# A change to a kernel

A Trainium2 kernel in raw Bass. Each change is traced through the code before it is run; then its result is given, and at the end why.

## The inputs

The reference program's inputs, by name, type and shape:

~~~text
L0_attn_x: float32 [8, 1024, 128]
L0_attn_Qw: float32 [128, 128]
L0_attn_Kw: float32 [128, 128]
L0_attn_Vw: float32 [128, 128]
L0_ffn_Wg: float32 [16, 128]
L0_ffn_bias_corr: float32 [16]
L0_ffn_W1: float32 [16, 64, 128]
L0_ffn_W2: float32 [16, 128, 64]
L0_ffn_Ws1: float32 [128, 128]
L0_ffn_Ws2: float32 [128, 128]
~~~

## The kernel

This version passes the check below. Parts that the changes do not touch are left out, as marked.

~~~python
from contextlib import ExitStack
import concourse.bass as bass
from concourse import mybir
F32 = mybir.dt.float32
F32R = mybir.dt.float32r
BF16 = mybir.dt.bfloat16
I32 = mybir.dt.int32
ALU = mybir.AluOpType
ACT = mybir.ActivationFunctionType
AX = mybir.AxisListType
P = 128
LN_EPS = 1e-5
# ... lines 13 to 21 left out
class FfnSems:
    def __init__(self, sem, tag):
# ... lines 24 to 26 left out
        self.shift_done = sem(tag + "shift_done")
        self.xn_done = sem(tag + "xn_done")
        self.xnT_done = sem(tag + "xnT_done")
        self.xf_done = sem(tag + "xf_done")
        self.xhi_done = sem(tag + "xhi_done")
        self.xlo_done = sem(tag + "xlo_done")
        self.lg_done = sem(tag + "lg_done")
        self.sig_done = sem(tag + "sig_done")
        self.route = sem(tag + "route")
# ... lines 36 to 44 stand in the diff
        self.oT_copied = sem(tag + "oT_copied")
        self.oTr_done = sem(tag + "oTr_done")
        self.res_done = sem(tag + "res_done")
class AttentionSems:
    def __init__(self, sem):
        self.stat = sem("a_stat")
        self.var_done = sem("a_var_done")
# ... lines 52 to 69 left out
def macaron_kernel(nc, x, Qw, Kw, Vw, Wg, bias_corr, W1, W2, Ws1, Ws2, out):
    B, S, D = x.shape
    E, I, _ = W1.shape
    NT = B * S // P
    TG = 4
    GT = TG * P
    NG = NT // TG
# ... lines 77 to 96 stand in the diff
        def sem(name):
            return ctx.enter_context(nc.semaphore(name))
        x_sb = sb("x_sb", [P, NT + PADT, D])
        w_raw = sb("w_raw", [P, 2 * NCH * P])
        w1_raw = w_raw[:, 0:NCH * P].rearrange("p (c n) -> p c n", n=P)
        w2_raw = w_raw[:, NCH * P:].rearrange("p (c n) -> p c n", n=P)
        qk_raw = sb("qk_raw", [P, 2, D])
        wg_raw = sb("wg_raw", [E, D])
        w1_hi = sb("w1_hi", [P, NCH, P], F32R)
        w1_lo = sb("w1_lo", [P, NCH, P], F32R)
        w2_hi = sb("w2_hi", [P, NCH, D], F32R)
        w2_lo = sb("w2_lo", [P, NCH, D], F32R)
        wgT = sb("wgT", [P, E])
        qkT = sb("qkT", [P, 2, P])
        m_hi = sb("m_hi", [P, P], F32R)
        m_f = sb("m_f", [P, P])
        m_lo = sb("m_lo", [P, P], F32R)
        vw = sb("vw", [P, D])
        bias_bc = sb("bias_bc", [P, E])
        ident = sb("ident", [P, P])
        identb = sb("identb", [P, P], BF16)
        maskb = sb("maskb", [P, P], BF16)
        earlier = sb("earlier", [P, TG, N_GRP, N_GRP])
        tick = sb("tick", [P, 1])
        neg_half = sb("neg_half", [P, QT])
        bn = sb("bn", [P, QT, 6])
        mv = sb("mv", [P, QT, 2])
# ... lines 124 to 130 stand in the diff
        inv = sb("inv", [P, TG, E])
        inv_u = sb("inv_u", [P, TG, E])
        inv_w = sb("inv_w", [P, TG, E])
        root = sb("root", [P, TG, E])
        choice = sb("choice", [P, TG, E])
        pair_hi = sb("pair_hi", [P, TG * N_GRP, 2])
        pair_lo = sb("pair_lo", [P, TG * N_GRP, 2])
# ... lines 138 to 144 left out
        masked = sb("masked", [P, TG, E])
        cand = sb("cand", [P, TG, E + 4])
        top8 = sb("top8", [P, TG, 8])
        wanted = sb("wanted", [P, TG, 8])
        marked = sb("marked", [P, TG, E + 4])
        chosen = sb("chosen", [P, TG, E])
# ... lines 151 to 158 stand in the diff
        g_hi = shared_r[:, 0:RING * GT].rearrange("p (r n) -> p r n", r=RING)
        g_lo = shared_r[:, RING * GT:].rearrange("p (r n) -> p r n", r=RING)
        oT = sb("oT", [P, GT])
        zn = sb("zn", [P, UN, QT, D])
        z_hi = sb("z_hi", [P, UN, S], F32R)
        z_lo = sb("z_lo", [P, UN, S], F32R)
        q_hi = shared_r[:, 0:UN * S].rearrange("p (u n) -> p u n", u=UN)
        q_lo = shared_r[:, UN * S:2 * UN * S].rearrange("p (u n) -> p u n", u=UN)
        nmax = sb("nmax", [P, UN, QT])
        rsum = sb("rsum", [P, UN, QT])
        rinv = sb("rinv", [P, 2, QT // 2])
# ... lines 170 to 183 stand in the diff
        u_ps = psum[:, 7, :]
        x_in = [sem(f"x_in{g}") for g in range(4)]
        x_rest = sem("x_rest")
        w1_in, w2_in, small_in = sem("w1_in"), sem("w2_in"), sem("small_in")
        const_done, self_done = sem("const_done"), sem("const_self")
        wt_done, wt_hi, wt_free = sem("wt_done"), sem("wt_hi"), sem("wt_free")
        m_done, m_copied, m_hi_done, m_ready = sem("m_done"), sem("m_copied"), sem("m_hi_done"), sem("m_ready")
        stored = sem("stored")
        FF = [FfnSems(sem, "f0_"), FfnSems(sem, "f1_")]
        AT = AttentionSems(sem)
        def wait(eng, s, value):
            if not (isinstance(value, int) and value <= 0):
                eng.wait_ge(s, value)
        block = ctx.enter_context(nc.Block())
        @block.sync
        def _(sp):
            for g in range(2):
                sp.dma_start(x_sb[:, TG * g:TG * (g + 1), :], x_v[:, TG * g:TG * (g + 1), :]).then_inc(x_in[g], 16)
            w1_rows = W1.rearrange("e i h -> (e i) h").rearrange("(c p) h -> p c h", p=P)
            sp.dma_start(w1_raw[:, 0:NC, :], w1_rows).then_inc(w1_in, 16)
            sp.dma_start(w1_raw[:, NC, :], Ws1).then_inc(w1_in, 16)
# ... lines 205 to 223 stand in the diff
            nc.gpsimd.affine_select(out=maskb[:], in_=maskb[:], compare_op=ALU.is_ge, fill=MASKED, base=0,
                                    pattern=[[-1, P]], channel_multiplier=1).then_inc(const_done, 1)
            nc.gpsimd.affine_select(out=earlier[:], in_=earlier[:], compare_op=ALU.is_gt, fill=0.0, base=0,
                                    pattern=[[0, TG], [1, N_GRP], [-1, N_GRP]], channel_multiplier=0).then_inc(const_done, 1)
            nc.gpsimd.memset(x_sb[:, NT:NT + PADT, :], 0.0).then_inc(const_done, 1)
            def inv_std(S_, n, tiles, readers=None):
                pool.wait_ge(S_.var_done, n + 1)
                if readers:
                    wait(pool, readers, n)
                nc.gpsimd.tensor_tensor(rstd[:, 0:tiles], mv[:, 0:tiles, 1], neg_half[:, 0:tiles],
                                        ALU.pow).then_inc(S_.rstd_done, 1)
            def ffn(F):
                def norm_root(g):
                    pool.wait_ge(F.wsum_done, g + 1)
                    wait(pool, F.scw_done, g)
                    nc.gpsimd.tensor_tensor(wroot[:], wsum[:], neg_half[:, 0:TG], ALU.pow).then_inc(F.norm_done, 1)
                def lo_part(m, j):
                    pool.wait_ge(F.sq_done, m + 1)
                    nc.gpsimd.tensor_tensor(g_lo[:, j % RING, :], g_f[:, j % RING, :], g_hi[:, j % RING, :].bitcast(F32),
                                            ALU.subtract).then_inc(F.glo_done, 1)
                def body(i, last):
                    for u in range(UN):
                        g = i * UN + u
                        for c in range(NCH):
                            j = u * NCH + c
# ... lines 249 to 262 stand in the diff
                with pool.Fori(1, NG // UN - 1) as i:
                    body(i, False)
                body(NG // UN - 1, True)
            ffn(FF[0])
            with pool.Fori(0, B + 1) as n:
                inv_std(AT, n, QT)
            ffn(FF[1])
        @block.scalar
        def _(sc):
            copy = lambda o, i, scale=1.0: nc.scalar.activation(o, i, ACT.Copy, scale=scale)
            sc.dma_start(w2_raw[:, 0:NC, :].rearrange("h c (j i) -> h (c j) i", i=I),
                         W2.rearrange("e h i -> h e i")).then_inc(w2_in, 16)
            sc.dma_start(w2_raw[:, NC, :], Ws2).then_inc(w2_in, 16)
            sc.dma_start(wg_raw[:], Wg).then_inc(small_in, 16)
            sc.dma_start(bias_bc[:], bias_corr.rearrange("(a e) -> a e", a=1).broadcast_to([P, E])).then_inc(small_in, 16)
            sc.dma_start(qk_raw[:, 0, :], Qw).then_inc(small_in, 16)
            sc.dma_start(qk_raw[:, 1, :], Kw).then_inc(small_in, 16)
            sc.dma_start(vw[:], Vw).then_inc(small_in, 16)
            def normalise(F, g):
                sc.wait_ge(F.shift_done, g + 1)
                wait(sc, F.xnT_done, g)
                for t in range(TG):
                    ins = nc.scalar.activation(xn[:, t, :], x_sb[:, bass.ds(g * TG + t, 1), :].rearrange("p t d -> p (t d)"),
                                               ACT.Identity, bias=shift[:, t:t + 1], scale=rstd[:, t:t + 1])
                ins.then_inc(F.xn_done, 1)
            sc.wait_ge(const_done, 5)
            copy(identb[:], ident[:]).then_inc(m_copied, 1)
            normalise(FF[0], 0)
            for w in range(5):
                sc.wait_ge(wt_done, w + 1)
                src = up_ps[w % 2]
                if w < 2:
                    copy(w1_hi[:, 4 * w:4 * w + 4, :].rearrange("p c n -> p (c n)"), src).then_inc(wt_hi, 1)
                elif w < 4:
                    copy(w2_hi[:, 4 * (w - 2):4 * (w - 2) + 4, :].rearrange("p c n -> p (c n)"), src).then_inc(wt_hi, 1)
                else:
                    copy(w1_hi[:, NC, :], src[:, 0:P])
                    copy(w2_hi[:, NC, :], src[:, P:2 * P])
                    copy(qkT[:].rearrange("p c n -> p (c n)"), src[:, 2 * P:4 * P]).then_inc(wt_hi, 1)
# ... lines 302 to 334 stand in the diff
                        for c in range(NCH):
                            j = u * NCH + c
                            if c == 0 and not (first and u == 0):
                                oT_copy(g - 1, 1 - u)
# ... lines 339 to 358 stand in the diff
                with sc.Fori(1, NG // UN - 1) as i:
                    body(i, False, False)
                body(NG // UN - 1, False, True)
                oT_copy(NG - 1, (NG - 1) % UN)
            def attention():
                A = AT
                def z_hi_copy(b, u, half):
                    sc.wait_ge(A.t_done, 2 * b + half + 1)
                    copy(z_hi[:, u, half * 512:half * 512 + 512], misc_ps).then_inc(A.zhi_done, 1)
                def q_hi_copy(b, u, half):
                    sc.wait_ge(A.q_done, 2 * b + half + 1)
                    copy(q_hi[:, u, half * 512:half * 512 + 512], misc_ps).then_inc(A.qhi_done, 1)
                def uT_copy(b, half):
                    sc.wait_ge(A.u_done, 2 * b + half + 1)
                    wait(sc, A.out_done, 2 * (b - 1) + half + 1)
                    copy(uT[:, half, :], u_ps).then_inc(A.uT_done, 1)
                def exp(b, t, u):
                    m = QT * b + t
                    sc.wait_ge(A.max_done, m + 1)
                    wait(sc, A.tp_done, m + 1 - PR)
# ... lines 379 to 381 left out
                def pT_copy(b, t):
                    m = QT * b + t
                    half, q0 = t // HQ, (t % HQ) * P
                    sc.wait_ge(A.tp_done, m + 1)
                    if t % HQ == 0:
                        wait(sc, A.u_done, 2 * (b - 1) + half + 1)
# ... lines 388 to 425 left out
        def _(v):
            tt = nc.vector.tensor_tensor
# ... lines 428 to 432 left out
            v.wait_ge(FF[0].stat, n_const)
            def lo_parts(w):
                v.wait_ge(wt_hi, w + 1)
                src = up_ps[w % 2]
                if w < 2:
                    cs = slice(4 * w, 4 * w + 4)
                    flat = lambda a: a[:, cs, :].rearrange("p c n -> p (c n)")
                    tt(flat(w1_lo), src, f32(flat(w1_hi)), ALU.subtract).then_inc(wt_free, 1)
                elif w < 4:
                    cs = slice(4 * (w - 2), 4 * (w - 2) + 4)
                    flat = lambda a: a[:, cs, :].rearrange("p c n -> p (c n)")
                    tt(flat(w2_lo), src, f32(flat(w2_hi)), ALU.subtract).then_inc(wt_free, 1)
                elif w == 4:
                    tt(w1_lo[:, NC, :], src[:, 0:P], f32(w1_hi[:, NC, :]), ALU.subtract)
                    tt(w2_lo[:, NC, :], src[:, P:2 * P], f32(w2_hi[:, NC, :]), ALU.subtract).then_inc(wt_free, 1)
            def carry():
                nc.vector.memset(tick[:], 0.0)
            def norm_stats(S_, n, tile0, tiles):
                for t in range(tiles):
                    nc.vector.bn_stats(bn[:, t, :], x_sb[:, bass.ds(tile0 + t, 1), :].rearrange("p t d -> p (t d)")).then_inc(S_.stat, 1)
            def norm_mean(S_, n, tiles, base):
                v.wait_ge(S_.stat, base + n * (2 * tiles) + tiles)
                carry()
                for t in range(tiles):
                    nc.vector.bn_aggr(mv[:, t, :], bn[:, t, :]).then_inc(S_.stat, 1)
            def norm_eps(S_, n, tiles, base):
                v.wait_ge(S_.stat, base + (n + 1) * (2 * tiles))
                nc.vector.tensor_scalar(mv[:, 0:tiles, 1], mv[:, 0:tiles, 1], LN_EPS, None, ALU.add).then_inc(S_.var_done, 1)
            def norm_apply(S_, n, tile0, tiles, dst, done):
                v.wait_ge(S_.rstd_done, n + 1)
                for t in range(tiles):
                    ins = nc.vector.tensor_scalar(dst[:, t, :], x_sb[:, bass.ds(tile0 + t, 1), :].rearrange("p t d -> p (t d)"),
                                                  mv[:, t, 0:1], rstd[:, t:t + 1], ALU.subtract, ALU.mult)
                ins.then_inc(done, 1)
            F0 = FF[0]
            def ffn(F, phase):
                base = n_const if phase == 0 else 0
                STEPS = (2, 7, 4, 6, 4, 4, 5, 5, 1, 0)
                N_ROUTE = sum(STEPS)
                def norm_shift(g):
                    v.wait_ge(F.rstd_done, g + 1)
                    wait(v, F.xn_done, g)
                    nc.vector.scalar_tensor_tensor(shift[:], mv[:, 0:TG, 0], -1.0, rstd[:, 0:TG],
                                                   ALU.mult, ALU.mult).then_inc(F.shift_done, 1)
                def norm(g):
                    norm_stats(F, g, g * TG, TG)
                    wait(v, F.shift_done, g)
                    norm_mean(F, g, TG, base)
                    norm_eps(F, g, TG, base)
# ... lines 482 to 488 stand in the diff
                    def do(ins):
                        ins.then_inc(F.route, 1)
                        at[1] += 1
                    def settled():
                        v.wait_ge(F.route, at[0] + at[1])
                    newton = (lambda: do(nc.vector.scalar_tensor_tensor(inv_u[:], inv[:], -0.5, score, ALU.mult, ALU.mult)),
                              lambda: do(tt(inv_w[:], inv_u[:], inv[:], ALU.mult)),
                              lambda: do(nc.vector.scalar_tensor_tensor(inv[:], inv_w[:], 1.5, inv[:], ALU.add, ALU.mult)))
                    if part == 0:
                        v.wait_ge(F.sig_done, g + 1)
                        wait(v, F.scw_done, g)
# ... lines 500 to 559 left out
                    if part == 7:
# ... lines 561 to 563 left out
                        do(nc.vector.scalar_tensor_tensor(chosen[:], marked[:, :, 0:E], PICKED, score, ALU.is_ge, ALU.mult))
                        do(nc.vector.scalar_tensor_tensor(chosen_root[:], marked[:, :, 0:E], PICKED, root[:], ALU.is_ge, ALU.mult))
                    if part == 8:
                        settled()
                        do(nc.vector.tensor_reduce(wsum[:], chosen[:], AX.X, ALU.add))
                        settled()
                        nc.vector.tensor_scalar(wsum[:], wsum[:], ROUTE_EPS, 1.0 / ROUTE_SCALE,
# ... lines 571 to 592 stand in the diff
                    nc.vector.scalar_tensor_tensor(xs, tr_ps, 0.5, xs, ALU.mult, ALU.add).then_inc(F.res_done, 1)
# ... lines 594 to 620 stand in the diff
                else:
                    v.wait_ge(AT.fin_done, 2 * B)
                norm(0)
                if phase == 0:
                    v.wait_ge(x_in[1], 16)
                norm(1)
                if phase == 0:
                    for w in range(5):
# ... lines 629 to 644 stand in the diff
                body(0, True, False)
                with v.Fori(1, NG // UN - 1) as i:
                    body(i, False, False)
                body(NG // UN - 1, False, True)
                residual(NG - 1)
            def attention():
                A = AT
                def z_lo_part(b, u, half):
                    v.wait_ge(A.zhi_done, 2 * b + half + 1)
                    cs = slice(half * 512, half * 512 + 512)
                    tt(z_lo[:, u, cs], misc_ps, f32(z_hi[:, u, cs]), ALU.subtract).then_inc(A.zlo_done, 1)
                def q_lo_part(b, u, half):
                    v.wait_ge(A.qhi_done, 2 * b + half + 1)
                    cs = slice(half * 512, half * 512 + 512)
                    tt(q_lo[:, u, cs], misc_ps, f32(q_hi[:, u, cs]), ALU.subtract).then_inc(A.qlo_done, 1)
                def row_max(b, t, u):
                    v.wait_ge(A.sc_done, QT * b + t + 1)
                    nc.vector.tensor_reduce(nmax[:, u, t:t + 1], sc_ps[t % 2][:, 0:(t + 1) * P], AX.X, ALU.max,
                                            negate=True).then_inc(A.max_done, 1)
                def norm(b, u):
                    wait(v, A.u_done, 2 * (b - 1))
                    norm_stats(A, b, b * QT, QT)
                    norm_mean(A, b, QT, 0)
                    norm_eps(A, b, QT, 0)
                    norm_apply(A, b, b * QT, QT, zn[:, u], A.zn_done)
                def finish(b, u, half):
                    v.wait_ge(A.exp_done, QT * b + HQ * (half + 1))
                    nc.vector.reciprocal(rinv[:, half, :], rsum[:, u, half * HQ:(half + 1) * HQ]).then_inc(A.rinv_done, 1)
                    v.wait_ge(A.rinv_done, 2 * b + half + 1)
                    v.wait_ge(A.out_done, 2 * b + half + 1)
                    for t in range(HQ):
                        xs = x_sb[:, bass.ds(b * QT + half * HQ + t, 1), :].rearrange("p t d -> p (t d)")
                        ins = nc.vector.scalar_tensor_tensor(xs, misc_ps[:, t * P:(t + 1) * P], rinv[:, half, t:t + 1], xs,
                                                             ALU.mult, ALU.add)
                    ins.then_inc(A.fin_done, 1)
# ... lines 680 to 699 left out
                v.wait_ge(FF[0].res_done, NG)
# ... lines 701 to 713 left out
        def _(pe):
            mm = nc.tensor.matmul
            def split3(out_, l_hi, l_lo, r_hi, r_lo, start=True, stop=True):
                mm(out_, l_hi, r_hi, start=start, stop=False)
                mm(out_, l_hi, r_lo, start=False, stop=False)
                return mm(out_, l_lo, r_hi, start=False, stop=stop)
            pe.wait_ge(const_done, 5)
            pe.wait_ge(w1_in, 32)
            for w in range(6):
# ... lines 723 to 732 left out
                elif w < 4:
                    srcs = [w2_raw[:, 4 * (w - 2) + c, :] for c in range(4)]
                elif w == 4:
                    srcs = [w1_raw[:, NC, :], w2_raw[:, NC, :], qk_raw[:, 0, :], qk_raw[:, 1, :]]
                else:
                    srcs = []
                    nc.tensor.transpose(dst[:, 0:E], wg_raw[:], ident[0:E, 0:E]).then_inc(wt_done, 1)
                for c, src in enumerate(srcs):
                    ins = nc.tensor.transpose(dst[:, c * P:(c + 1) * P], src, ident[:])
# ... lines 742 to 748 stand in the diff
            def ffn(F):
# ... lines 750 to 780 stand in the diff
                        wait(pe, F.oT_copied, g - 1)
                    split3(o_ps[u], w2_hi[:, c, :], w2_lo[:, c, :], g_hi[:, j % RING, :], g_lo[:, j % RING, :],
                           start=(c == 0), stop=(c == NCH - 1)).then_inc(F.down_done, 1)
                def o_transpose(g, copied):
                    pe.wait_ge(F.oT_copied, g + 1)
                    pe.wait_ge(F.xf_done, copied)
                    wait(pe, F.res_done, g)
                    for t in range(TG):
                        ins = nc.tensor.transpose(tr_ps[:, t * P:(t + 1) * P], oT[:, t * P:(t + 1) * P], ident[:])
                    ins.then_inc(F.oTr_done, 1)
                def body(i, first, last):
                    for u in range(UN):
                        g = i * UN + u
                        for c in range(NCH):
# ... lines 795 to 825 stand in the diff
                    if half == 0:
                        pe.wait_ge(A.zn_done, b + 1)
                        wait(pe, A.fin_done, 2 * (b - 1))
                        wait(pe, A.qlo_done, 2 * b)
                    else:
                        pe.wait_ge(A.zlo_done, 2 * b + 1)
                    for t in range(HQ):
                        ins = nc.tensor.transpose(misc_ps[:, t * P:(t + 1) * P], zn[:, u, half * HQ + t, :], ident[:])
                    ins.then_inc(A.t_done, 1)
                def q_product(b, u, half):
# ... lines 836 to 840 left out
                    split3(misc_ps, m_hi[:], m_lo[:], z_hi[:, u, cs], z_lo[:, u, cs]).then_inc(A.q_done, 1)
                def score(b, t, u):
                    if t % HQ == 0:
                        pe.wait_ge(A.qlo_done, 2 * b + t // HQ + 1)
                    wait(pe, A.exp_done, QT * b + t - 1)
# ... lines 846 to 848 left out
                    for c0 in range(0, w, 512):
                        c1 = min(c0 + 512, w)
                        ins = split3(dst[:, c0:c1], q_hi[:, u, qs], q_lo[:, u, qs], z_hi[:, u, c0:c1], z_lo[:, u, c0:c1],
                                     stop=(c1 < w))
                    mm(dst[:, t * P:w], identb[:], maskb[:], start=False, stop=True).then_inc(A.sc_done, 1)
                def prob_transpose(b, t):
                    m = QT * b + t
                    pe.wait_ge(A.exp_done, m + 1)
                    wait(pe, A.pT_done, m)
                    for k in range(t + 1):
                        ins = nc.tensor.transpose(tp_ps[:, k * P:(k + 1) * P], prob[:, t % PR, k * P:(k + 1) * P], ident[:])
                    ins.then_inc(A.tp_done, 1)
                def mix(b, u, half, k0, k1):
                    last = (half + 1) * HQ
                    if k0 == 0:
                        pe.wait_ge(A.pT_done, QT * b + last)
                        wait(pe, A.uT_done, 2 * b + half)
                    for k in range(k0, k1):
                        q0 = max(0, k - half * HQ) * P
                        ins = mm(u_ps[:, q0:], zn[:, u, k, :], pT[half][:, k, q0:], start=(k == 0), stop=(k == last - 1))
                    if k1 == last:
                        ins.then_inc(A.u_done, 1)
                def values(b, half):
                    pe.wait_ge(A.uT_done, 2 * b + half + 1)
                    if half == 0:
                        wait(pe, A.qlo_done, min(2 * b + 4, 2 * B + 1) if isinstance(b, int) else 2 * b + 4)
                    else:
                        pe.wait_ge(A.fin_done, 2 * b + 1)
                    for t in range(HQ):
                        ins = mm(misc_ps[:, t * P:(t + 1) * P], uT[:, half, t * P:(t + 1) * P], vw[:], start=True, stop=True)
# ... lines 879 to 926 left out
def kernel(**inputs):
# ... lines 928 to 937 left out
    shape = inputs["L0_attn_x"].shape
# ... lines 939 to 942 left out
~~~

## The check

Each version is built for the chip and then run in the instruction-level simulator with its race detector on. The run must end, and the outputs must be finite and agree with the reference within bounds. A version can fail by a data race, a semaphore race, a deadlock, NaN or inf, wrong values, a read of memory that it has not written, or a refusal by the build. The simulator fills memory that was never written with NaN and refuses most reads of bytes that still belong to an earlier tile. The race detector takes semaphore waits and drains, with what follows from them, as order. Queue order serves between TensorE's matmuls and transposes, except in the row-tile case below; on another engine it does not order a compute instruction's write after an earlier compute instruction's read, whatever the distance. It also counts as data races, when nothing orders them, two engines on one PSUM bank and 32-partition quadrant, reads included; two matmuls from different row tiles of one tiling mode into one bank and quadrant; and two Pool instructions in which different Q7 cores both read or both write the same 16 partitions, the cores being counted from each operand's start partition. A wait on an engine's compute instruction covers its earlier compute instructions. Most reads of SBUF or PSUM bytes last written under another tensor's name are refused, padding included.

## Change 1, to the kernel above

~~~diff
--- before.py
+++ after.py
@@ -36,9 +36,12 @@
         self.wsum_done = sem(tag + "wsum_done")
         self.norm_done = sem(tag + "norm_done")
         self.scw_done = sem(tag + "scw_done")
+        self.scwT_done = sem(tag + "scwT_done")
+        self.wT_done = sem(tag + "wT_done")
+        self.w_stored = sem(tag + "w_stored")
+        self.w_loaded = sem(tag + "w_loaded")
         self.up_done = sem(tag + "up_done")
         self.s_done = sem(tag + "s_done")
-        self.sT_done = sem(tag + "sT_done")
         self.sq_done = sem(tag + "sq_done")
         self.glo_done = sem(tag + "glo_done")
         self.down_done = sem(tag + "down_done")
@@ -77,20 +80,19 @@
     F = E * I + Ws1.shape[0]
     NCH = F // P
     NC = E * I // P
-    TH = 3
-    FT = F // TH
-    NU = TG * TH
-    XE = F // I
     QT = S // P
     EG = E // N_GRP
     UN = 2
-    AHEAD = 3
+    AHEAD = 4
+    HB = 3
     RING = 6
+    PREP = 4
     PR = 4
     PADT = QT
-    assert D == P and Ws1.shape[0] == P and (NCH * UN) % RING == 0 and NG % UN == 0 and FT % P == 0
+    assert D == P and Ws1.shape[0] == P and NCH * UN % RING == 0 and NCH * UN % HB == 0 and NG % UN == 0 and PADT >= 2 * TG
     x_v = x.rearrange("b (t p) d -> p (b t) d", p=P)
     out_v = out.rearrange("b (t p) d -> p (b t) d", p=P)
+    scratch = nc.dram_tensor("scratch", [2, NG, E, GT], F32, kind="Internal").ap()
     with ExitStack() as ctx:
         def sb(name, shape, dt=F32):
             return ctx.enter_context(nc.sbuf_tensor(name, shape, dt))
@@ -124,7 +126,7 @@
         rstd = sb("rstd", [P, QT])
         shift = sb("shift", [P, TG])
         xn = sb("xn", [P, TG, D])
-        x_f = sb("x_f", [P, GT])
+        x_f = sb("x_f", [P, UN, GT])
         x_hi = sb("x_hi", [P, UN, GT], F32R)
         x_lo = sb("x_lo", [P, UN, GT], F32R)
         scores = sb("scores", [P, UN, TG, E])
@@ -151,8 +153,10 @@
         wsum = sb("wsum", [P, TG])
         chosen_root = sb("chosen_root", [P, TG, E])
         wroot = sb("wroot", [P, TG])
-        scw = sb("scw", [P, UN, TG, XE])
-        s_sb = sb("s_sb", [P, UN, TG, F])
+        scw = sb("scw", [P, TG, E])
+        wT = sb("wT", [E, GT])
+        wb = sb("wb", [P, UN, NC, GT])
+        s_sb = sb("s_sb", [P, HB, GT])
         shared = sb("shared", [P, PR * S])
         shared_r = sb("shared_r", [P, 2 * RING * GT], F32R)
         g_f = shared[:, 0:RING * GT].rearrange("p (r n) -> p r n", r=RING)
@@ -170,14 +174,14 @@
         prob = shared[:].rearrange("p (r n) -> p r n", r=PR)
         HQ = QT // 2
         pT = [w_raw[:, 0:HQ * HQ * P].rearrange("p (k q) -> p k q", k=HQ),
-              s_sb[:, 1].rearrange("p t f -> p (t f)")[:, 0:QT * HQ * P].rearrange("p (k q) -> p k q", k=QT)]
-        uT = sb("uT", [P, 2, HQ * P])
+              wb[:, 1].rearrange("p c n -> p (c n)")[:, 0:QT * HQ * P].rearrange("p (k q) -> p k q", k=QT)]
+        uT = s_sb[:, 0:2, :]
         psum = ctx.enter_context(nc.psum_tensor("psum", [P, 8, 512], F32))
-        up_ps = [psum[:, 0, :], psum[:, 1, :]]
-        sT_ps = [psum[:, 2, :], psum[:, 3, :]]
-        o_ps = [psum[:, 4, :], psum[:, 5, :]]
-        tr_ps = psum[:, 6, :]
-        lg_ps = psum[:, 7, :]
+        up_ps = [psum[:, b, :] for b in range(HB)]
+        o_ps = [psum[:, 3, :], psum[:, 4, :]]
+        tr_ps = psum[:, 5, :]
+        lg_ps = psum[:, 6, :]
+        wT_ps = psum[:, 7, :]
         sc_ps = [psum[:, 0:2, :].rearrange("p a n -> p (a n)"), psum[:, 2:4, :].rearrange("p a n -> p (a n)")]
         tp_ps = psum[:, 4:6, :].rearrange("p a n -> p (a n)")
         misc_ps = psum[:, 6, :]
@@ -205,19 +209,42 @@
             for g in range(2, 4):
                 sp.dma_start(x_sb[:, TG * g:TG * (g + 1), :], x_v[:, TG * g:TG * (g + 1), :]).then_inc(x_in[g], 16)
             sp.dma_start(x_sb[:, 4 * TG:NT, :], x_v[:, 4 * TG:NT, :]).then_inc(x_rest, 16)
-            def store(g):
-                sp.wait_ge(FF[1].res_done, g + 1)
-                sp.dma_start(out_v[:, bass.ds(g * TG, TG), :], x_sb[:, bass.ds(g * TG, TG), :]).then_inc(stored, 16)
-            with sp.Fori(0, NG) as g:
-                store(g)
+            def ffn(phase):
+                F = FF[phase]
+                def spread(n, u):
+                    sp.wait_ge(F.wT_done, n + 1)
+                    row = scratch[phase, bass.ds(n, 1)].rearrange("n e t -> (n e) t")
+                    sp.dma_start(row, wT[:]).then_inc(F.w_stored, 16)
+                    sp.wait_ge(F.w_stored, 16 * (n + 1))
+                    if not (isinstance(n, int) and n < 2):
+                        sp.wait_ge(F.s_done, NCH * (n - 1) + 1)
+                    for e in range(P // I):
+                        src = scratch[phase, bass.ds(n, 1)].rearrange("n (c e) t -> (n e) c t", e=P // I)[e:e + 1]
+                        sp.dma_start(wb[e * I:(e + 1) * I, u], src.broadcast_to([I, NC, GT])).then_inc(F.w_loaded, 16)
+                def store(g):
+                    sp.wait_ge(F.res_done, g + 1)
+                    sp.dma_start(out_v[:, bass.ds(g * TG, TG), :], x_sb[:, bass.ds(g * TG, TG), :]).then_inc(stored, 16)
+                for n in range(2 * UN):
+                    spread(n, n % UN)
+                    if phase == 1 and n == 2 * UN - 1:
+                        store(n - 3)
+                with sp.Fori(2, NG // UN) as i:
+                    for u in range(UN):
+                        spread(i * UN + u, u)
+                        if phase == 1:
+                            store(i * UN + u - 3)
+                if phase == 1:
+                    for g in range(NG - 3, NG):
+                        store(g)
+            ffn(0)
+            ffn(1)
             sp.wait_ge(stored, 16 * NG)
         @block.gpsimd
         def _(pool):
             nc.gpsimd.memset(ident[:], 0.0).then_inc(self_done, 1)
             nc.gpsimd.memset(maskb[:], 0.0).then_inc(self_done, 1)
             nc.gpsimd.memset(earlier[:], 1.0).then_inc(self_done, 1)
-            nc.gpsimd.memset(neg_half[:], -0.5)
-            nc.gpsimd.memset(scw[:], 1.0).then_inc(const_done, 1)
+            nc.gpsimd.memset(neg_half[:], -0.5).then_inc(const_done, 1)
             pool.wait_ge(self_done, 3)
             nc.gpsimd.affine_select(out=ident[:], in_=ident[:], compare_op=ALU.not_equal, fill=1.0, base=0,
                                     pattern=[[-1, P]], channel_multiplier=1).then_inc(const_done, 1)
@@ -249,14 +276,15 @@
                             if not (last and j + AHEAD >= UN * NCH):
                                 lo_part(i * (UN * NCH) + j + AHEAD, (j + AHEAD) % (UN * NCH))
                             if c == 2 and not last:
-                                inv_std(F, g + 3, TG, F.xn_done)
-                            if c == 7 and not last:
-                                norm_root(g + 2)
-                inv_std(F, 0, TG)
-                inv_std(F, 1, TG, F.xn_done)
+                                inv_std(F, g + PREP, TG, F.xn_done)
+                            if c == 8 and not last:
+                                norm_root(g + 3)
+                for n in range(3):
+                    inv_std(F, n, TG, F.xn_done)
                 norm_root(0)
-                inv_std(F, 2, TG, F.xn_done)
+                inv_std(F, 3, TG, F.xn_done)
                 norm_root(1)
+                norm_root(2)
                 for m in range(AHEAD):
                     lo_part(m, m)
                 body(0, False)
@@ -302,33 +330,37 @@
             sc.wait_ge(wt_done, 6)
             copy(wgT[:], up_ps[1][:, 0:E]).then_inc(wt_hi, 1)
             sc.wait_ge(m_done, 1)
-            copy(m_f[:], sT_ps[0][:, 0:P], scale=float(D) ** -0.5).then_inc(m_copied, 1)
+            copy(m_f[:], up_ps[2][:, 0:P], scale=float(D) ** -0.5).then_inc(m_copied, 1)
             sc.wait_ge(m_copied, 2)
             copy(m_hi[:], m_f[:]).then_inc(m_hi_done, 1)
             def ffn(F, phase):
-                def x_copy(g):
+                def x_copy(g, u):
                     sc.wait_ge(F.xnT_done, g + 1)
-                    wait(sc, F.xlo_done, g)
-                    wait(sc, F.lg_done, g)
-                    copy(x_f[:], tr_ps).then_inc(F.xf_done, 1)
+                    wait(sc, F.xlo_done, g - 1)
+                    wait(sc, F.lg_done, g - 1)
+                    copy(x_f[:, u, :], tr_ps).then_inc(F.xf_done, 1)
                 def x_hi_copy(g, u):
                     sc.wait_ge(F.xf_done, g + 1)
-                    wait(sc, F.up_done, NU * (g - 1))
-                    copy(x_hi[:, u, :], x_f[:]).then_inc(F.xhi_done, 1)
+                    wait(sc, F.up_done, NCH * (g - 1))
+                    copy(x_hi[:, u, :], x_f[:, u, :]).then_inc(F.xhi_done, 1)
                 def sigmoid(g, u):
                     sc.wait_ge(F.lg_done, g + 1)
                     wait(sc, F.scw_done, g - 1)
                     nc.scalar.activation(scores[:, u].rearrange("p t e -> p (t e)"), lg_ps[:, 0:TG * E],
                                          ACT.Sigmoid).then_inc(F.sig_done, 1)
+                def wT_copy(g):
+                    sc.wait_ge(F.scwT_done, g + 1)
+                    wait(sc, F.w_stored, 16 * g)
+                    copy(wT[:], wT_ps[0:E, :]).then_inc(F.wT_done, 1)
                 def oT_copy(g, u):
                     sc.wait_ge(F.down_done, NCH * (g + 1))
                     wait(sc, F.oTr_done, g)
                     copy(oT[:], o_ps[u]).then_inc(F.oT_copied, 1)
                 def square(m, j):
-                    sc.wait_ge(F.sT_done, m + 1)
+                    sc.wait_ge(F.s_done, m + 1)
                     wait(sc, F.down_done, m + 1 - RING)
-                    nc.scalar.activation(g_hi[:, j % RING, :], sT_ps[j % 2], ACT.Square)
-                    nc.scalar.activation(g_f[:, j % RING, :], sT_ps[j % 2], ACT.Square).then_inc(F.sq_done, 1)
+                    nc.scalar.activation(g_hi[:, j % RING, :], s_sb[:, j % HB, :], ACT.Square)
+                    nc.scalar.activation(g_f[:, j % RING, :], s_sb[:, j % HB, :], ACT.Square).then_inc(F.sq_done, 1)
                 def body(i, first, last):
                     for u in range(UN):
                         g = i * UN + u
@@ -339,20 +371,25 @@
                             if not (last and j + AHEAD >= UN * NCH):
                                 square(i * (UN * NCH) + j + AHEAD, (j + AHEAD) % (UN * NCH))
                             if c == 0 and not last:
+                                sigmoid(g + 3, 1 - u)
+                            if c == 1 and not last:
+                                wT_copy(g + 2)
+                            if c == 4 and not last:
                                 x_hi_copy(g + 2, u)
-                            if c == 4 and not last:
-                                normalise(F, g + 3)
-                            if c == 6 and not last:
-                                x_copy(g + 3)
-                            if c == 8 and not last:
-                                sigmoid(g + 3, 1 - u)
-                for g in range(3):
-                    if phase == 1 or g > 0:
-                        normalise(F, g)
-                    x_copy(g)
-                    if g < 2:
-                        x_hi_copy(g, g)
-                    sigmoid(g, g % UN)
+                            if c == 5 and not last:
+                                normalise(F, g + PREP)
+                            if c == 7 and not last:
+                                x_copy(g + PREP, u)
+                for n in range(PREP):
+                    if phase == 1 or n > 0:
+                        normalise(F, n)
+                    x_copy(n, n % UN)
+                    if n < 2:
+                        x_hi_copy(n, n)
+                    if n < 3:
+                        sigmoid(n, n % UN)
+                    if 1 <= n <= 2:
+                        wT_copy(n - 1)
                 for m in range(AHEAD):
                     square(m, m)
                 body(0, True, False)
@@ -482,7 +519,7 @@
                     norm_shift(g)
                 def x_lo_part(g, u):
                     v.wait_ge(F.xhi_done, g + 1)
-                    tt(x_lo[:, u, :], x_f[:], f32(x_hi[:, u, :]), ALU.subtract).then_inc(F.xlo_done, 1)
+                    tt(x_lo[:, u, :], x_f[:, u, :], f32(x_hi[:, u, :]), ALU.subtract).then_inc(F.xlo_done, 1)
                 def route(g, u, part):
                     at = [g * N_ROUTE, sum(STEPS[:part])]
                     score = scores[:, u]
@@ -571,22 +608,21 @@
                                                 ALU.add, ALU.mult).then_inc(F.wsum_done, 1)
                     if part == 9:
                         v.wait_ge(F.norm_done, g + 1)
-                        wait(v, F.s_done, NU * (g - 1))
-                        tt(scw[:, u, :, 0:E], chosen_root[:], wroot[:].unsqueeze(2).to_broadcast([P, TG, E]),
+                        wait(v, F.scwT_done, g)
+                        tt(scw[:], chosen_root[:], wroot[:].unsqueeze(2).to_broadcast([P, TG, E]),
                            ALU.mult).then_inc(F.scw_done, 1)
                     assert at[1] == sum(STEPS[:part + 1])
-                def gate(g, j, u):
-                    third, t = divmod(j, TG)
-                    if j == 0:
-                        v.wait_ge(F.scw_done, g + 1)
-                        wait(v, F.sT_done, NCH * (g - 1))
-                    v.wait_ge(F.up_done, NU * g + j + 1)
-                    e = FT // I
-                    wide = lambda a: a.rearrange("p (e i) -> p e i", i=I)
-                    nc.vector.scalar_tensor_tensor(
-                        wide(s_sb[:, u, t, third * FT:(third + 1) * FT]), wide(up_ps[j % 2][:, 0:FT]), 0.0,
-                        scw[:, u, t, third * e:(third + 1) * e].unsqueeze(2).to_broadcast([P, e, I]),
-                        ALU.max, ALU.mult).then_inc(F.s_done, 1)
+                def gate(g, c, m, j, u):
+                    if c == 0:
+                        v.wait_ge(F.w_loaded, 32 * (g + 1))
+                    v.wait_ge(F.up_done, m + 1)
+                    wait(v, F.sq_done, m + 1 - HB)
+                    s_, h_ = s_sb[:, j % HB, :], up_ps[j % HB]
+                    if c < NC:
+                        ins = nc.vector.scalar_tensor_tensor(s_, h_, 0.0, wb[:, u, c, :], ALU.max, ALU.mult)
+                    else:
+                        ins = nc.vector.tensor_scalar(s_, h_, 0.0, None, ALU.max)
+                    ins.then_inc(F.s_done, 1)
                 def residual(g):
                     v.wait_ge(F.oTr_done, g + 1)
                     xs = x_sb[:, bass.ds(g * TG, TG), :].rearrange("p t d -> p (t d)")
@@ -594,27 +630,31 @@
                 def body(i, first, last):
                     for u in range(UN):
                         g = i * UN + u
-                        for j in range(NU):
-                            if not (last and u == UN - 1):
-                                gate(g + 1, j, 1 - u)
+                        for c in range(NCH):
+                            j = u * NCH + c
+                            m = i * (UN * NCH) + j
+                            if j + AHEAD < UN * NCH:
+                                gate(g + (c + AHEAD) // NCH, (c + AHEAD) % NCH, m + AHEAD, j + AHEAD, (j + AHEAD) // NCH)
+                            elif not last:
+                                gate(g + 1, (c + AHEAD) % NCH, m + AHEAD, (j + AHEAD) % (UN * NCH), 0)
                             if not last:
-                                if j == 0:
+                                if c == 0:
+                                    route(g + 2, u, 9)
+                                    if phase == 0 and first and u == 0:
+                                        v.wait_ge(x_rest, 16)
+                                    norm_stats(F, g + PREP, (g + PREP) * TG, TG)
+                                if c == 1:
+                                    wait(v, F.shift_done, g + PREP)
+                                    norm_mean(F, g + PREP, TG, base)
+                                if c == 2:
+                                    norm_eps(F, g + PREP, TG, base)
+                                if c == 4:
+                                    norm_shift(g + PREP)
+                                if c == 5:
                                     x_lo_part(g + 2, u)
-                                    if phase == 0 and first:
-                                        v.wait_ge(x_in[3] if u == 0 else x_rest, 16)
-                                    norm_stats(F, g + 3, (g + 3) * TG, TG)
-                                if j == 1:
-                                    wait(v, F.shift_done, g + 3)
-                                    norm_mean(F, g + 3, TG, base)
-                                if j == 2:
-                                    norm_eps(F, g + 3, TG, base)
-                                if j == 4:
-                                    norm_shift(g + 3)
-                                if 1 <= j <= 9:
-                                    route(g + 2, u, j - 1)
-                                if j == 11:
-                                    route(g + 2, u, 9)
-                            if j == 6 and not (first and u == 0):
+                                for part in ((), (0,), (1,), (2,), (3,), (4,), (5,), (6, 7), (8,))[c]:
+                                    route(g + 3, 1 - u, part)
+                            if c == 4 and not (first and u == 0):
                                 residual(g - 1)
                 if phase == 0:
                     v.wait_ge(x_in[0], 16)
@@ -629,16 +669,21 @@
                         lo_parts(w)
                     v.wait_ge(small_in, 16 * 5)
                 x_lo_part(0, 0)
-                for part in range(10):
-                    route(0, 0, part)
-                x_lo_part(1, 1)
                 if phase == 0:
                     v.wait_ge(x_in[2], 16)
                 norm(2)
+                x_lo_part(1, 1)
+                for part in range(10):
+                    route(0, 0, part)
+                if phase == 0:
+                    v.wait_ge(x_in[3], 16)
+                norm(3)
                 for part in range(10):
                     route(1, 1, part)
-                for j in range(NU):
-                    gate(0, j, 0)
+                for part in range(9):
+                    route(2, 0, part)
+                for c in range(AHEAD):
+                    gate(0, c, c, c, 0)
                 if phase == 0:
                     v.wait_ge(m_hi_done, 1)
                     tt(m_lo[:], m_f[:], f32(m_hi[:]), ALU.subtract).then_inc(m_ready, 1)
@@ -742,7 +787,7 @@
                 if srcs:
                     ins.then_inc(wt_done, 1)
             pe.wait_ge(wt_hi, 5)
-            mm(sT_ps[0][:, 0:P], qkT[:, 0, :], qkT[:, 1, :], start=True, stop=True).then_inc(m_done, 1)
+            mm(up_ps[2][:, 0:P], qkT[:, 0, :], qkT[:, 1, :], start=True, stop=True).then_inc(m_done, 1)
             pe.wait_ge(wt_hi, 6)
             pe.wait_ge(wt_free, 5)
             pe.wait_ge(m_copied, 2)
@@ -750,31 +795,27 @@
                 def xn_transpose(g):
                     pe.wait_ge(F.xn_done, g + 1)
                     wait(pe, F.xf_done, g)
-                    wait(pe, F.res_done, g - 3)
+                    wait(pe, F.res_done, g - PREP)
                     for t in range(TG):
                         ins = nc.tensor.transpose(tr_ps[:, t * P:(t + 1) * P], xn[:, t, :], ident[:])
                     ins.then_inc(F.xnT_done, 1)
-                def logits(g):
+                def logits(g, u):
                     pe.wait_ge(F.xf_done, g + 1)
                     wait(pe, F.sig_done, g)
                     for t in range(TG):
-                        ins = mm(lg_ps[:, t * E:(t + 1) * E], x_f[:, t * P:(t + 1) * P], wgT[:], start=True, stop=True)
+                        ins = mm(lg_ps[:, t * E:(t + 1) * E], x_f[:, u, t * P:(t + 1) * P], wgT[:], start=True, stop=True)
                     ins.then_inc(F.lg_done, 1)
-                def up(g, j, u):
-                    third, t = divmod(j, TG)
-                    if j == 0:
+                def w_transpose(g):
+                    pe.wait_ge(F.scw_done, g + 1)
+                    wait(pe, F.wT_done, g)
+                    for t in range(TG):
+                        ins = nc.tensor.transpose(wT_ps[0:E, t * P:(t + 1) * P], scw[:, t, :], ident[:])
+                    ins.then_inc(F.scwT_done, 1)
+                def up(g, c, m, j, u):
+                    if c == 0:
                         pe.wait_ge(F.xlo_done, g + 1)
-                    wait(pe, F.s_done, NU * g + j - 1)
-                    ts, fs = slice(t * P, (t + 1) * P), slice(third * FT, (third + 1) * FT)
-                    split3(up_ps[j % 2][:, 0:FT], x_hi[:, u, ts], x_lo[:, u, ts],
-                           w1_hi[:].rearrange("p c n -> p (c n)")[:, fs],
-                           w1_lo[:].rearrange("p c n -> p (c n)")[:, fs]).then_inc(F.up_done, 1)
-                def s_transpose(g, c, m, j, u):
-                    pe.wait_ge(F.s_done, NU * g + TG * (c // (FT // P) + 1))
-                    wait(pe, F.sq_done, m - 1)
-                    for t in range(TG):
-                        ins = nc.tensor.transpose(sT_ps[j % 2][:, t * P:(t + 1) * P], s_sb[:, u, t, c * P:(c + 1) * P], ident[:])
-                    ins.then_inc(F.sT_done, 1)
+                    wait(pe, F.s_done, m + 1 - HB)
+                    split3(up_ps[j % HB], w1_hi[:, c, :], w1_lo[:, c, :], x_hi[:, u, :], x_lo[:, u, :]).then_inc(F.up_done, 1)
                 def down(g, c, m, j, u):
                     pe.wait_ge(F.glo_done, m + 1)
                     if c == 0:
@@ -795,31 +836,32 @@
                             j = u * NCH + c
                             m = i * (UN * NCH) + j
                             if j + AHEAD < UN * NCH:
-                                s_transpose(g + (c + AHEAD) // NCH, (c + AHEAD) % NCH, m + AHEAD, j + AHEAD, (j + AHEAD) // NCH)
+                                up(g + (c + AHEAD) // NCH, (c + AHEAD) % NCH, m + AHEAD, j + AHEAD, (j + AHEAD) // NCH)
                             elif not last:
-                                s_transpose(g + 1, (c + AHEAD) % NCH, m + AHEAD, (j + AHEAD) % (UN * NCH), 0)
+                                up(g + 1, (c + AHEAD) % NCH, m + AHEAD, (j + AHEAD) % (UN * NCH), 0)
+                            if c == 1 and not last:
+                                w_transpose(g + 2)
+                            if c == 3 and not (first and u == 0):
+                                o_transpose(g - 1, NG + 2 if last else g + PREP)
                             if c == 6 and not last:
-                                xn_transpose(g + 3)
+                                xn_transpose(g + PREP)
                             if c == 8 and not last:
-                                logits(g + 3)
-                            if c == 4 and not (first and u == 0):
-                                o_transpose(g - 1, NG + 1 if last else g + 3)
-                            if not (last and u == UN - 1):
-                                for n in range(NU * c // NCH, NU * (c + 1) // NCH):
-                                    up(g + 1, n, 1 - u)
+                                logits(g + PREP, u)
                             down(g, c, m, j, u)
-                for g in range(3):
-                    xn_transpose(g)
-                    logits(g)
-                for n in range(NU):
-                    up(0, n, 0)
+                for n in range(PREP):
+                    xn_transpose(n)
+                    if n < 3:
+                        logits(n, n % UN)
+                    if 1 <= n <= 2:
+                        w_transpose(n - 1)
                 for c in range(AHEAD):
-                    s_transpose(0, c, c, c, 0)
+                    up(0, c, c, c, 0)
+                logits(PREP - 1, (PREP - 1) % UN)
                 body(0, True, False)
                 with pe.Fori(1, NG // UN - 1) as i:
                     body(i, False, False)
                 body(NG // UN - 1, False, True)
-                o_transpose(NG - 1, NG + 1)
+                o_transpose(NG - 1, NG + 2)
             def attention():
                 A = AT
                 def z_transpose(b, u, half):
~~~

### Trace

1. Hunks in order.
 - Semaphores: `sT_done` goes; `scwT_done`, `wT_done`, `w_stored`, `w_loaded` come, per FFN.
 - Constants: AHEAD 4, HB 3, PREP 4; DRAM `scratch`.
 - Buffers: `x_f` gets two slots; `scw` one slot; `wT`, `wb`, a three-slot `s_sb`; `pT[1]` lies in `wb[:, 1]`, `uT` in `s_sb`.
 - PSUM: `up_ps` banks 0-2, `o_ps` 3-4, `tr_ps` 5, `lg_ps` 6, `wT_ps` 7.
 - SP: `spread` stores `wT` and loads it back broadcast into `wb`; `store` is interleaved.
 - Pool: `neg_half` memset carries the increment; `norm_root` runs one group further ahead.
 - Scalar, Vector, PE: up products come out transposed already; gate uses `wb`; new prologues and body slots.

2. Constants. The route tuple `[c]` has nine entries, so NCH = 9, NC = 8. `gate` waits `32 * (g + 1)` while `spread` issues `P // I` loads of 16 each, which agrees with I = 64, E = 16. `const_done` still totals five: `neg_half`, three `affine_select`, and the pad memset. The wait for 5 is met.

3. Space. With QT = 8, `wb` 32768 + `s_sb` 6144 + `x_f` 4096 + `wT` 2048 + `scw` 256 = 45312 bytes. Before, `s_sb` 36864 + `uT` 4096 + `x_f` 2048 + `scw` 576 = 43584. Growth is under 2 KiB and the full total cannot be formed.

4. Can the up/gate/square ring collide? `up` waits `s_done >= m + 1 - HB`, so bank m % 3 has been read by gate m-3. `gate` waits `up_done >= m + 1` and `sq_done >= m + 1 - HB`, so `s_sb` slot m % 3 has been squared. 18 % 3 = 0 keeps the slots aligned across trips. `square` waits `down_done >= m + 1 - RING`, and `lo_part` follows `sq_done`, so `g_lo` inherits that order.

5. Does the start jam? Vector runs x_lo 0, norm 2, x_lo 1, route 0, norm 3, route 1, route 2 parts 0-8, then gate. Norm 2 needs `xn_done >= 2`; Scalar's `normalise(1)` precedes `wT_copy(0)`. Norm 3 needs `normalise(2)`, behind `wT_copy(0)`, which needs `scw_done >= 1` from route 0, earlier on Vector. Pool's `inv_std(3)` sits behind `norm_root(0)`, whose `wsum_done` also comes from route 0. Route 1 part 9 needs `norm_root(1)`, which needs `scw_done >= 1`. PE's `up(3)` needs gate 0, and the three earlier ups do not. `sigmoid(3)` is in the body, after `logits(3)`. No cycle appears.

6. Middle trip, group g. `x_hi_copy(g+2)` waits for `up_done >= 9 * (g+1)`; at c = 4 PE has issued the last up of g. `x_copy(g+4)` waits for x_lo and logits of g+2, the slot's former readers; `xlo_done` also implies its x_hi copy. `xn_transpose(g+4)` waits for `res_done >= g`, so residual g-1 has released bank 5. `sigmoid(g+3)` waits `scw_done >= g+2`, so scores of g+1 are free. These hold.

7. Last trip. The last non-final group is NG-3, so x copies reach group NG+1 and `xf_done` reaches NG+2, matching `NG + 2`. Groups NG and NG+1 read eight padded tiles, zeroed and covered by `PADT >= 2 * TG`. `wT_copy` and `w_transpose` stop at NG-1, and `spread` runs exactly NG times.

8. Aliases. `pT[1]` needs 8 * 4 * 128 = 4096 elements, exactly 8 * 512 of `wb[:, 1]`, under the same tensor. `uT` is two slots of 512 in `s_sb`. Vector waits `FF[0].res_done` for NG before attention and `AT.fin_done` for 2B before phase 1, and phase 1's loads depend on `wT_done`, downstream of that. Some attention waits are not printed.

9. The `wT` and `scratch` path. `wT_copy(g)` waits `w_stored >= 16 * g`, so the earlier store has read `wT`. SP waits `w_stored >= 16 * (n + 1)` before loading, and only one store is outstanding, so that count is unambiguous.

10. `w_loaded`: can one group's count be filled by another's loads? For n >= 2, `sp.wait_ge(F.s_done, NCH * (n - 1) + 1)` requires the first gate of group n-1, which itself waited `w_loaded >= 32 * n`. For n = 2 that is `s_done >= 10`, thus `w_loaded >= 64` before the next load. All earlier loads have then landed; the +1 in the wait gives this.

11. For n = 1 the guard `isinstance(n, int) and n < 2` skips that wait. SP issues spread 0's two loads, then waits only `wT_done >= 2` and `w_stored >= 32`, then issues spread 1's two loads on the same `w_loaded`. Neither wait depends on spread 0's loads.

12. Is `wT_done >= 2` really reachable before gate 0? It needs `wT_copy(1)`, `w_transpose(1)` and `scw_done >= 2`, from route 1 part 9. Vector issues that before route 2 and before `gate(0, 0, ...)`. `wT_copy(1)` waits `w_stored >= 16`, not a load. So four loads, 64 increments in total, can be outstanding when `gate` waits for 32.

13. Could queue order on SP save it? The Trainium skill's DMA page states that completion is not FIFO per issuing engine and that two in-flight DMAs sharing one semaphore can fill each other's count: each engine's partial increment counts by itself. So 32 can be met by parts of spread 1 while `wb[:, 0]` is incomplete. The wait is met by differing increments, and the gate's read of `wb` loses its order as a consequence. Phase 1 repeats the shape on its own semaphore.

14. Other shared DMA counts: `stored` is waited only at its full total, and `w1_in` at both loads' 32. Those are not ambiguous.

15. Weighing. No deadlock, bank conflict or illegal operand was found. The fault is `w_loaded` at value 32 with spread 1's increments unordered against the wait. Its ordering hole is there by structure in the prologue, before any output. The data race on `wb[:, 0]` is its result, so the semaphore race is expected to be reported first.

Verdict before the run: it fails with a semaphore race (chance of passing: 12 in 100).

### Result

The version passed the check.

## Why change 1 passed

A near version deadlocked:

~~~text
DeadlockException: Deadlock detected!
simulate(): machine quiescent with 26 timeline(s) still parked — deadlock:
  core 0 I-2082: parked on SemWait { wait: SyncWait { sync_type: semaphore, id: 120, ant_name: Some("f0_rstd_done"), wait_mode: sem_ge_imm, wait_value: Some(2), wait_reg: None }, receive_overhead_ns: 11 }
  core 0 I-276: parked on SemWait { wait: SyncWait { sync_type: semaphore, id: 130, ant_name: Some("f0_wsum_done"), wait_mode: sem_ge_imm, wait_value: Some(1), wait_reg: None }, receive_overhead_ns: 35 }
[cut]
~~~

From that version to this one:

~~~diff
--- before.py
+++ after.py
@@ -280,8 +280,10 @@
                             if c == 8 and not last:
                                 norm_root(g + 3)
-                for n in range(PREP):
+                for n in range(3):
                     inv_std(F, n, TG, F.xn_done)
-                    if n < 3:
-                        norm_root(n)
+                norm_root(0)
+                inv_std(F, 3, TG, F.xn_done)
+                norm_root(1)
+                norm_root(2)
                 for m in range(AHEAD):
                     lo_part(m, m)
@@ -849,6 +851,6 @@
                 for n in range(PREP):
                     xn_transpose(n)
-                    if n > 0:
-                        logits(n - 1, (n - 1) % UN)
+                    if n < 3:
+                        logits(n, n % UN)
                     if 1 <= n <= 2:
                         w_transpose(n - 1)
~~~

The near version broke in the prologue, where five engines start in fixed queue order.

Vector runs `norm(0)`, `norm(1)`, `norm(2)` before `route(0, 0, part)`. Each `norm_shift(g)` waits `rstd_done >= g + 1`. So Pool must issue `for n in range(3): inv_std(...)` before `norm_root(0)`. `inv_std(3)` may follow it, since `norm(3)` comes after route 0.

The near version put `norm_root(0)` straight after `inv_std(0)`. Pool then waits for `f0_wsum_done` 1 and Vector, in `norm(1)`, for `f0_rstd_done` 2: the two printed waits, each behind the other.

Its PE order closed a second cycle, by the code; the message is cut. `sigmoid(0)` precedes `normalise(1)` on Scalar and needs `logits(0)`, which stood behind `xn_transpose(1)`, which needs `normalise(1)`. Now `logits(n, n % UN)` follows `xn_transpose(n)`.

`w_loaded` is held by `sp.wait_ge(F.w_stored, 16 * (n + 1))`. Store 1 follows spread 0's loads on SP. All have leading dims divisible by 16 (16 rows, 64 partitions), so each uses all 16 DMA engines. The Trainium skill's DMA page says an increment lands only after every earlier write from its engine. Hence 32 on `w_stored` means spread 0's loads landed. How the checker derives this is not shown.

On a chip. No chip run of this version is shown, and a pass in the simulator leaves that open.

The trace in hindsight. Step 11 went wrong: "Neither wait depends on spread 0's loads." It assumed that a wait on the store's semaphore says nothing about loads queued before that store. `sp.dma_start(row, wT[:])` of spread 1 follows those loads on SP. With E = 16 it covers all 16 engines, as the 64-partition loads do, so its strongly ordered increments come after them.

Step 12's 64 outstanding increments therefore cannot occur: the second pair of loads is issued only after the first pair has landed. Step 13 cited a page warning about increments of DMAs in flight together. That page's example against inferring completion has a later DMA on one engine, which is not this case. Its conclusion that 32 can be met by parts of spread 1 is therefore false. Step 15 inherits the error.

Step 5 reached the right conclusion but left the decisive order unchecked. It never set `inv_std` 0 to 2 ahead of `norm_root(0)` against Vector's `norm(1)`, nor `logits(0)` ahead of `xn_transpose(1)` against Scalar's `sigmoid(0)`.

To carry over. When a prologue is reordered across engines, write out each queue's wait order and check that every producer stands before the wait it feeds. Before calling a shared DMA semaphore ambiguous, check whether a waited later DMA on the same queue covers every engine of the earlier ones, since its strongly ordered increments then follow their writes.
